# Start values of the PSUM-bank "emptied" semaphores and the output-store semaphores, with the wait thresholds that go with them

A Trainium2 kernel in raw Bass, reviewed for correctness before it was run.

## The reference

~~~python
import numpy as np
import jax
import jax.numpy as jnp
def _softmax(x, axis=-1):
    return jax.nn.softmax(x, axis=axis)
def _gelu(x):
    return jax.nn.gelu(x, approximate=True)
def _silu(x):
    return jax.nn.silu(x)
def _sigmoid(x):
    return jax.nn.sigmoid(x)
def _layernorm(x, axis=-1, eps=1e-5):
    m = jnp.mean(x, axis=axis, keepdims=True)
    v = jnp.var(x, axis=axis, keepdims=True)
    return (x - m) / jnp.sqrt(v + eps)
def _scatter_add(tgt, idx, src, axis=0):
    return tgt.at[idx].add(src)
def _segment_sum(src, seg, n):
    return jax.ops.segment_sum(src, seg, n)
kernel_name = 'mk_adj_preln_d4_adj_256_c9c8c5'
def setup_inputs(seed: int = 0):
    np.random.seed(seed)
    _w = jnp.asarray
    def _rec_inputs():
        import jax
        import jax.numpy as jnp
        _gk = jax.random.key(seed)
        x = 7.22e-05 + 1 * jax.random.normal(jax.random.fold_in(_gk, 1), (32, 512, 256), jnp.float32)
        _a = jax.random.bernoulli(jax.random.fold_in(_gk, 2), 0.0625, (32, 512, 512))
        _a = jnp.logical_or(_a, jnp.swapaxes(_a, -1, -2))
        _a = jnp.logical_or(_a, jnp.eye(512, dtype=bool))
        adj = _a.astype(jnp.int32)
        return x, adj
    x, adj = _rec_inputs()
    def _L0_gnn_setup():
        import jax, jax.numpy as jnp
        import numpy as np
        NEG_INF = -1000000000.0
        LEAKY_ALPHA = 0.2
        key = jax.random.key(seed)
        k1, k2, k3, k4 = jax.random.split(key, 4)
        B, N, Din, Dout = (16, 2048, 256, 256)
        h = jax.random.normal(k1, (B, N, Din), dtype=jnp.float32)
        adj = jax.random.randint(k2, (B, N, N), 0, 2, dtype=jnp.int32)
        W = jax.random.normal(k3, (Din, Dout), dtype=jnp.float32) * (1.0 / np.sqrt(Din))
        a = jax.random.normal(k4, (2 * Dout,), dtype=jnp.float32) * (1.0 / np.sqrt(2 * Dout))
        return {'h': h, 'adj': adj, 'W': W, 'a': a}
    _L0_gnn_all = _L0_gnn_setup()
    _L0_gnn_in = {k: v for k, v in _L0_gnn_all.items() if k in ('W', 'a', )}
    del _L0_gnn_all
    def _L1_gnn_setup():
        import math
        import jax, jax.numpy as jnp
        import numpy as np
        B, N, E, H = (1, 4096, 256, 8)
        D = E // H
        key = jax.random.key(seed)
        ks = jax.random.split(key, 10)
        s = 1.0 / math.sqrt(E)
        return {'x': jax.random.normal(ks[0], (B, N, E), dtype=jnp.float32), 'adjacency': jax.random.randint(ks[1], (B, N, N), 0, 2, dtype=jnp.int32), 'Wq': jax.random.normal(ks[2], (E, E), dtype=jnp.float32) * s, 'bq': jnp.zeros((E,), dtype=jnp.float32), 'Wk': jax.random.normal(ks[3], (E, E), dtype=jnp.float32) * s, 'bk': jnp.zeros((E,), dtype=jnp.float32), 'Wv': jax.random.normal(ks[4], (E, E), dtype=jnp.float32) * s, 'bv': jnp.zeros((E,), dtype=jnp.float32), 'Wo': jax.random.normal(ks[5], (E, E), dtype=jnp.float32) * s, 'bo': jnp.zeros((E,), dtype=jnp.float32)}
    _L1_gnn_all = _L1_gnn_setup()
    _L1_gnn_in = {k: v for k, v in _L1_gnn_all.items() if k in ('Wq', 'bq', 'Wk', 'bk', 'Wv', 'bv', 'Wo', 'bo', )}
    del _L1_gnn_all
    def _L2_gnn_setup():
        import jax, jax.numpy as jnp
        import numpy as np
        NEG_INF = -9000000000000000.0
        LEAKY_SLOPE = 0.2
        key = jax.random.key(seed)
        k1, k2, k3, k4, k5, k6 = jax.random.split(key, 6)
        B, N, D = (512, 200, 256)
        hidden = jax.random.normal(k1, (B, N, D), dtype=jnp.float32)
        adj = jax.random.randint(k2, (B, N, N), 0, 5, dtype=jnp.int32)
        a0 = jax.random.normal(k3, (D,), dtype=jnp.float32)
        a1 = jax.random.normal(k4, (D,), dtype=jnp.float32)
        a2 = jax.random.normal(k5, (D,), dtype=jnp.float32)
        a3 = jax.random.normal(k6, (D,), dtype=jnp.float32)
        return {'hidden': hidden, 'adj': adj, 'a0': a0, 'a1': a1, 'a2': a2, 'a3': a3}
    _L2_gnn_all = _L2_gnn_setup()
    _L2_gnn_in = {k: v for k, v in _L2_gnn_all.items() if k in ('a0', 'a1', 'a2', 'a3', )}
    del _L2_gnn_all
    def _L3_gnn_setup():
        import jax, jax.numpy as jnp
        import numpy as np
        NEG_INF = -1000000000.0
        LEAKY_SLOPE = 0.2
        key = jax.random.key(seed)
        k1, k2, k3, k4 = jax.random.split(key, 4)
        B, N, D_in, D_out = (8, 2048, 256, 256)
        x = jax.random.normal(k1, (B, N, D_in), dtype=jnp.float32)
        adj_matrix = jax.random.randint(k2, (B, N, N), 0, 2, dtype=jnp.int32)
        W = jax.random.normal(k3, (D_out, D_in), dtype=jnp.float32) / np.sqrt(D_in)
        a = jax.random.normal(k4, (1, 2 * D_out), dtype=jnp.float32) / np.sqrt(2 * D_out)
        return {'x': x, 'adj_matrix': adj_matrix, 'W': W, 'a': a}
    _L3_gnn_all = _L3_gnn_setup()
    _L3_gnn_in = {k: v for k, v in _L3_gnn_all.items() if k in ('W', 'a', )}
    del _L3_gnn_all
    return {
        "x": x,
        "adj": adj,
        "L0_gnn_W": _L0_gnn_in["W"],
        "L0_gnn_a": _L0_gnn_in["a"],
        "L1_gnn_Wq": _L1_gnn_in["Wq"],
        "L1_gnn_bq": _L1_gnn_in["bq"],
        "L1_gnn_Wk": _L1_gnn_in["Wk"],
        "L1_gnn_bk": _L1_gnn_in["bk"],
        "L1_gnn_Wv": _L1_gnn_in["Wv"],
        "L1_gnn_bv": _L1_gnn_in["bv"],
        "L1_gnn_Wo": _L1_gnn_in["Wo"],
        "L1_gnn_bo": _L1_gnn_in["bo"],
        "L2_gnn_a0": _L2_gnn_in["a0"],
        "L2_gnn_a1": _L2_gnn_in["a1"],
        "L2_gnn_a2": _L2_gnn_in["a2"],
        "L2_gnn_a3": _L2_gnn_in["a3"],
        "L3_gnn_W": _L3_gnn_in["W"],
        "L3_gnn_a": _L3_gnn_in["a"],
    }
def reference(x, adj, L0_gnn_W, L0_gnn_a, L1_gnn_Wq, L1_gnn_bq, L1_gnn_Wk, L1_gnn_bk, L1_gnn_Wv, L1_gnn_bv, L1_gnn_Wo, L1_gnn_bo, L2_gnn_a0, L2_gnn_a1, L2_gnn_a2, L2_gnn_a3, L3_gnn_W, L3_gnn_a):
    import jax
    import jax.numpy as jnp
    def _L0_gnn_ref(h, adj, W, a):
        import jax, jax.numpy as jnp
        import numpy as np
        NEG_INF = -1000000000.0
        LEAKY_ALPHA = 0.2
        Wh = jnp.einsum('bnd,de->bne', h, W)
        Dout = Wh.shape[-1]
        a1, a2 = (a[:Dout], a[Dout:])
        f_i = Wh @ a1
        f_j = Wh @ a2
        e = f_i[:, :, None] + f_j[:, None, :]
        e = jax.nn.leaky_relu(e, negative_slope=LEAKY_ALPHA)
        e = jnp.where(adj > 0, e, NEG_INF)
        alpha = jax.nn.softmax(e, axis=-1)
        out = jnp.einsum('bij,bjd->bid', alpha, Wh)
        return jax.nn.elu(out)
    def _L1_gnn_ref(x, adjacency, Wq, bq, Wk, bk, Wv, bv, Wo, bo):
        import math
        import jax, jax.numpy as jnp
        import numpy as np
        B, N, E, H = (1, 4096, 256, 8)
        D = E // H
        b, n, e = x.shape
        def heads(y):
            return y.reshape(b, n, H, D).transpose(0, 2, 1, 3)
        q = heads(x @ Wq.T + bq)
        k = heads(x @ Wk.T + bk)
        v = heads(x @ Wv.T + bv)
        scores = jnp.einsum('bhnd,bhmd->bhnm', q, k) / math.sqrt(D)
        mask = adjacency[:, None, :, :] == 0
        scores = jnp.where(mask, -jnp.inf, scores)
        w = jax.nn.softmax(scores, axis=-1)
        out = jnp.einsum('bhnm,bhmd->bhnd', w, v)
        out = out.transpose(0, 2, 1, 3).reshape(b, n, e)
        return out @ Wo.T + bo
    def _L2_gnn_ref(hidden, adj, a0, a1, a2, a3):
        import jax, jax.numpy as jnp
        import numpy as np
        NEG_INF = -9000000000000000.0
        LEAKY_SLOPE = 0.2
        def edge_score(a):
            s = jnp.einsum('bid,bjd->bij', hidden * a, hidden)
            return jax.nn.leaky_relu(s, LEAKY_SLOPE)
        e0, e1, e2, e3 = (edge_score(a0), edge_score(a1), edge_score(a2), edge_score(a3))
        alpha = jnp.where(adj == 1, e0, NEG_INF)
        alpha = jnp.where(adj == 2, e1, alpha)
        alpha = jnp.where(adj == 3, e2, alpha)
        alpha = jnp.where(adj == 4, e3, alpha)
        alpha = jax.nn.softmax(alpha, axis=-1)
        return jnp.matmul(alpha, hidden)
    def _L3_gnn_ref(x, adj_matrix, W, a):
        import jax, jax.numpy as jnp
        import numpy as np
        NEG_INF = -1000000000.0
        LEAKY_SLOPE = 0.2
        h = jnp.einsum('bnd,od->bno', x, W)
        D = h.shape[-1]
        a_left, a_right = (a[0, :D], a[0, D:])
        e = (h @ a_left)[:, :, None] + (h @ a_right)[:, None, :]
        e = jnp.where(e > 0, e, LEAKY_SLOPE * e)
        e = jnp.where(adj_matrix == 0, NEG_INF, e)
        alpha = jax.nn.softmax(e, axis=-1)
        return jnp.einsum('bij,bjd->bid', alpha, h)
    h = jnp.maximum(_layernorm(x, axis=-1), 0.0)
    x = x + _L0_gnn_ref(h, adj, L0_gnn_W, L0_gnn_a)
    h = jnp.maximum(_layernorm(x, axis=-1), 0.0)
    x = x + _L1_gnn_ref(h, adj, L1_gnn_Wq, L1_gnn_bq, L1_gnn_Wk, L1_gnn_bk, L1_gnn_Wv, L1_gnn_bv, L1_gnn_Wo, L1_gnn_bo)
    h = jnp.maximum(_layernorm(x, axis=-1), 0.0)
    x = x + _L2_gnn_ref(h, adj, L2_gnn_a0, L2_gnn_a1, L2_gnn_a2, L2_gnn_a3)
    h = jnp.maximum(_layernorm(x, axis=-1), 0.0)
    x = x + _L3_gnn_ref(h, adj, L3_gnn_W, L3_gnn_a)
    return x
_drawn_inputs = setup_inputs
def setup_inputs(seed=0):
    import zlib
    import numpy as np
    out = dict(_drawn_inputs(seed))
    spreads = {'L1_gnn_bq': (0.0, 0.8),
     'L1_gnn_bk': (0.0, 0.8),
     'L1_gnn_bv': (0.0, 0.1),
     'L1_gnn_bo': (0.0, 0.1)}
    factors = {'L3_gnn_a': 3.534}
    for name, (base, spread) in spreads.items():
        noise = np.random.default_rng([zlib.crc32(name.encode()), seed]).standard_normal(out[name].shape)
        drawn = base * np.exp(spread * noise) if base else spread * noise
        out[name] = jnp.asarray(drawn.astype(out[name].dtype))
    for name, factor in factors.items():
        out[name] = (out[name] * factor).astype(out[name].dtype)
    return out
~~~

## The kernel before

This version passed the check below.

Parts that the change does not touch are left out, as marked.

~~~python
from contextlib import ExitStack
import concourse.bass as bass
from concourse import mybir
P = 128
SLOTS = 2
F32 = mybir.dt.float32
F16 = mybir.dt.float16
BF16 = mybir.dt.bfloat16
I16 = mybir.dt.int16
I32 = mybir.dt.int32
ALU = mybir.AluOpType
ACT = mybir.ActivationFunctionType
AX = mybir.AxisListType.X
MAX = bass.bass_isa.ReduceOp.max
EPS = 1e-5
SLOPE = 0.2
EDGE_FILL = -9e15
MASKED = -1e30
LOWEST = -3e38
EDGE_TYPES = 4
LAYERS = 4
GAT = (0, 3)
class Signal:
    def __init__(self, nc, ctx, name, per_round):
        self.sem = ctx.enter_context(nc.semaphore(name))
        self.per_round = per_round
    def wait(self, engine, rnd, k):
        engine.wait_ge(self.sem, rnd * self.per_round + k)
    def wait_second(self, engine, rnd, k, sem, value):
        second_wait(engine, sem, value, self.sem, rnd * self.per_round + k)
def second_wait(engine, sem, value, round_sem, round_value):
    if not isinstance(round_value, int):
        round_value = engine.to_reg(round_value)
    engine.wait_ge(sem, value)
    engine.wait_ge(round_sem, round_value)
class Bank:
    def __init__(self, nc, ctx, index, tensor):
        self.tensor = tensor
        self.filled = ctx.enter_context(nc.semaphore(f"bank{index}_filled"))
        self.emptied = ctx.enter_context(nc.semaphore(f"bank{index}_emptied"))
        self.per_round = 0
def gnn_stack_kernel(nc, x, adj, W0, a0_vec, Wq, bq, Wk, bk, Wv, bv, Wo, bo,
                     e0, e1, e2, e3, W3, a3_vec, out):
    B, N, D = x.shape
    H = 8
    HD = D // H
    NT = N // P
    DC = D // P
    ROUNDS = B // SLOTS
    HPG = P // HD
    GROUPS = H // HPG
    ITEMS = SLOTS * H
    QK_SCALE = float(HD) ** -0.5
# ... lines 54 to 57 left out
    with ExitStack() as ctx:
        def sb(name, shape, dt):
            return ctx.enter_context(nc.sbuf_tensor(name, shape, dt))
        def sem(name):
            return ctx.enter_context(nc.semaphore(name))
# ... lines 63 to 122 left out
        banks = [Bank(nc, ctx, i, ctx.enter_context(nc.psum_tensor(f"bank{i}", [P, N], F32)))
                 for i in range(8)]
        RINGS = {"product": (0, 1, 2), "turned": (3, 4, 5), "mixed": (6, 7)}
# ... lines 126 to 160 left out
                            yield "product", ("scores", i, t)
                        if what == "turn":
                            yield "turned", ("probs", i, t)
                        if what == "mix":
                            yield "mixed", ("heads", i)
                        if what == "project":
                            for k in range(GROUPS):
                                yield "turned", ("rden", i, k)
                            for j in range(NT // 2):
                                yield "product", ("wo", i, j)
                if l == 2:
                    for c in range(EDGE_TYPES):
                        for s in slots:
                            for t in range(NT):
                                yield "product", ("edge", c, s, t)
                    for s in slots:
                        for j in range(NT):
                            yield "turned", ("eprobs", s, j)
                    for s in slots:
                        for t in range(NT):
                            yield "mixed", ("emix", s, t)
        place, used = {}, {name: 0 for name in RINGS}
        for name, key in fills():
            bank = banks[RINGS[name][used[name] % len(RINGS[name])]]
            used[name] += 1
            place[key] = (bank, bank.per_round)
            bank.per_round += 1
        def await_empty(pe, rnd, key):
            bank, nth = place[key]
            pe.wait_ge(bank.emptied, rnd * bank.per_round + nth)
            return bank.tensor
        def await_filled(engine, rnd, key):
            bank, nth = place[key]
            engine.wait_ge(bank.filled, rnd * bank.per_round + nth + 1)
            return bank.tensor
        def await_chain_and_filled(engine, rnd, key, links):
            bank, nth = place[key]
            second_wait(engine, dve_chain, links, bank.filled, rnd * bank.per_round + nth + 1)
            return bank.tensor
        def await_read(engine, rnd, keys):
            last = {}
            for key in keys:
                bank, nth = place[key]
                last[id(bank)] = bank, nth
            for bank, nth in last.values():
                engine.wait_ge(bank.emptied, rnd * bank.per_round + nth + 1)
        def filled(key):
            return place[key][0].filled
        def emptied(key):
            return place[key][0].emptied
        def hT_keys(l, s):
            return [("hT", l, s, k) for k in range(DC)]
        consts_in = sem("consts_in")
        consts_made = sem("consts_made")
        consts_chain = sem("consts_chain")
        setup_filled = sem("setup_filled")
        setup_emptied = sem("setup_emptied")
        setup_done = sem("setup_done")
        x_in = [Signal(nc, ctx, f"x_in{s}", 16) for s in slots]
        adj_in_sem = [Signal(nc, ctx, f"adj_in_sem{s}", 16) for s in slots]
        stored = [Signal(nc, ctx, f"stored{s}", 16) for s in slots]
        adj_ready = Signal(nc, ctx, "adj_ready", SLOTS)
        adj_used = Signal(nc, ctx, "adj_used", SLOTS)
        var_ready = Signal(nc, ctx, "var_ready", LAYERS * SLOTS)
        norm_ready = Signal(nc, ctx, "norm_ready", LAYERS * SLOTS)
        h_ready = Signal(nc, ctx, "h_ready", LAYERS * SLOTS)
        gm_ready = Signal(nc, ctx, "gm_ready", 2 * SLOTS)
        gmax_ready = Signal(nc, ctx, "gmax_ready", 2 * SLOTS)
        rows_ready = Signal(nc, ctx, "rows_ready", 2 * SLOTS)
        outer_ready = Signal(nc, ctx, "outer_ready", 2 * SLOTS * NT)
        gat_probs = Signal(nc, ctx, "gat_probs", 2 * SLOTS)
        elu_out = Signal(nc, ctx, "elu_out", SLOTS)
        split_ready = Signal(nc, ctx, "split_ready", SLOTS * 2 * GROUPS)
        STACKED = 2 * GROUPS * HPG * 4 * 16
        stacked = [Signal(nc, ctx, f"stacked{s}", STACKED) for s in slots]
# ... lines 236 to 247 left out
        CONST_DMAS = 5 + 1 + 4 + 2 + 2 * GROUPS + EDGE_TYPES * DC
        block = ctx.enter_context(nc.Block())
        @block.sync
        def _(sp):
            def const(dst, src):
                sp.dma_start(dst, src).then_inc(consts_in, 16)
            def row(v, lo_, size):
                return v[lo_:lo_ + size].rearrange("(o d) -> o d", o=1).partition_broadcast(P).squeeze(1)
# ... lines 256 to 270 left out
                for k in range(DC):
                    const(edge_a[:, c, k:k + 1], a[k * P:(k + 1) * P].rearrange("(p o) -> p o", o=1))
            for s in slots:
                sp.dma_start(xs[:, s], x_nodes[s]).then_inc(x_in[s].sem, 16)
                sp.dma_start(adj_in[:, s], adj_rows[s]).then_inc(adj_in_sem[s].sem, 16)
            def one_round(rnd, last):
                for s in slots:
                    for f in range(2 * GROUPS):
                        split_ready.wait(sp, rnd, s * 2 * GROUPS + f + 1)
                        keys, gr = divmod(f, GROUPS)
                        stack = (qs, ks)[keys]
                        for quarter, part in enumerate(((hi, lo, hi, lo), (hi, hi, lo, lo))[keys]):
                            for hh in range(HPG):
                                sp.dma_start(stack[HD * quarter:HD * (quarter + 1), s, gr * HPG + hh],
                                             part[HD * hh:HD * (hh + 1), s, f]).then_inc(stacked[s].sem, 16)
                if not last:
                    for s in slots:
                        adj_ready.wait(sp, rnd, s + 1)
                        sp.dma_start(adj_in[:, s], adj_rows[rnd * SLOTS + (SLOTS + s)]).then_inc(adj_in_sem[s].sem, 16)
                for s in slots:
                    await_read(sp, rnd, [("gat", LAYERS - 1, s, t) for t in range(NT)])
                    sp.dma_start(out_nodes[rnd * SLOTS + s], hs[:, s]).then_inc(stored[s].sem, 16)
                    if not last:
                        sp.dma_start(xs[:, s], x_nodes[rnd * SLOTS + (SLOTS + s)]).then_inc(x_in[s].sem, 16)
            if ROUNDS > 1:
                with sp.Fori(0, ROUNDS - 1) as rnd:
                    one_round(rnd, False)
            one_round(ROUNDS - 1, True)
            for s in slots:
                stored[s].wait(sp, ROUNDS - 1, 16)
        @block.gpsimd
        def _(pool):
            nc.gpsimd.memset(ident[:, :], 0.0).then_inc(consts_chain, 1)
            nc.gpsimd.memset(identb[:, :], 0.0).then_inc(consts_chain, 1)
            nc.gpsimd.memset(ones[:, :], 1.0).then_inc(consts_made, 1)
            nc.gpsimd.memset(minus_half[:, :], -0.5).then_inc(consts_made, 1)
            for s in slots:
                nc.gpsimd.memset(wh[:, s, :, D:D + 1], 1.0).then_inc(consts_made, 1)
            pool.wait_ge(consts_chain, 2)
            for m in (ident, identb):
                nc.gpsimd.affine_select(out=m[:, :], in_=m[:, :], compare_op=ALU.not_equal, fill=1.0, base=0,
                                        pattern=[[-1, P]], channel_multiplier=1).then_inc(consts_made, 1)
            pool.wait_ge(setup_done, 2)
            def clamp_adjacency(rnd):
                for s in slots:
                    adj_in_sem[s].wait_second(pool, rnd, 16, consts_chain, 2)
                    adj_used.wait_second(pool, rnd, s + 1, consts_chain, 2)
                    nc.gpsimd.tensor_scalar(adjc[:, s].rearrange("p t n -> p (t n)"),
                                            adj_in[:, s].rearrange("p t n -> p (t n)"),
                                            5.0, -1.0, ALU.min, ALU.max).then_inc(adj_ready.sem, 1)
            def normalise(rnd, l, s):
                nonlocal links
                var_ready.wait(pool, rnd, l * SLOTS + s + 1)
                nc.gpsimd.tensor_tensor(rstd[:, s], veps[:, s], minus_half[:, :], ALU.pow).then_inc(pool_chain, 1)
                links += 1
                pool.wait_ge(pool_chain, links)
                nc.gpsimd.tensor_tensor(shift[:, s], negm[:, s], rstd[:, s], ALU.mult).then_inc(norm_ready.sem, 1)
            def one_round(rnd, last):
                nonlocal links
                links = 0
                pool.sem_clear(pool_chain)
                for l in range(LAYERS):
# ... lines 333 to 339 left out
                    if l == 1:
                        for s in slots:
                            h_ready.wait(pool, rnd, l * SLOTS + s + 1)
                            nc.gpsimd.tensor_tensor(xs[:, s], xs[:, s], bo_bc[:, :].unsqueeze(1).to_broadcast([P, NT, D]),
                                                    ALU.add).then_inc(bo_added.sem, 1)
                        for s in slots:
                            bank, nth = place[("scores", s * H + H - 1, NT - 1)]
                            second_wait(pool, consts_chain, 2, bank.filled, rnd * bank.per_round + nth + 1)
                            nc.gpsimd.memset(edge[s], EDGE_FILL).then_inc(edge_cleared.sem, 1)
                if not last:
                    clamp_adjacency(rnd + 1)
            links = 0
            pool.sem_inc(adj_used.sem, SLOTS)
            clamp_adjacency(0)
            if ROUNDS > 1:
                with pool.Fori(0, ROUNDS - 1) as rnd:
                    one_round(rnd, False)
            one_round(ROUNDS - 1, True)
        @block.scalar
        def _(act):
            act.wait_ge(consts_in, CONST_DMAS * 16)
            nc.scalar.mul(qk_bias[:, 0:GROUPS], qk_bias[:, 0:GROUPS], QK_SCALE).then_inc(setup_done, 1)
            act.wait_ge(setup_done, 2)
            def copy_out(rnd, key, dst, src=lambda bank: bank[:, :]):
                bank = await_filled(act, rnd, key)
                nc.scalar.copy(dst, src(bank)).then_inc(emptied(key), 1)
            def features(rnd, l, s):
                norm_ready.wait(act, rnd, l * SLOTS + s + 1)
                if l == 0:
                    stored[s].wait(act, rnd, 0)
                for t in range(NT):
                    last = nc.scalar.activation(hs[:, s, t], xs[:, s, t], ACT.Relu, bias=shift[:, s, t:t + 1],
                                                scale=rstd[:, s, t:t + 1])
                last.then_inc(h_ready.sem, 1)
            def gat(rnd, l):
                gi = GAT.index(l)
                for s in slots:
                    for j in range(NT // 2):
                        copy_out(rnd, ("wh", l, s, j), wh[:, s, 2 * j:2 * j + 2, 0:D],
                                 lambda bank: bank[:, :].rearrange("p (a d) -> p a d", a=2))
                for s in slots:
                    await_read(act, rnd, [("f", l, s)])
                    nc.scalar.activation(bcol[:, s], g[:, s], ACT.Exp, bias=ngmax[:, s, 0:1])
                    nc.scalar.activation(dcol[:, s], g[:, s], ACT.Exp, bias=ngmax[:, s, 1:2], scale=SLOPE)
                    nc.scalar.activation(z_hi[s], z_hi[s], ACT.Exp, scale=SLOPE - 1.0)
                    nc.scalar.activation(z_lo[s], z_lo[s], ACT.Exp, scale=1.0 - SLOPE).then_inc(rows_ready.sem, 1)
                    rows_ready.wait(act, rnd, gi * SLOTS + s + 1)
                    for j in range(NT):
                        nc.scalar.activation(pT[:, s, j], z_lo[s], ACT.Copy,
                                             scale=bcol[:, s, j:j + 1]).then_inc(outer_ready.sem, 1)
                if l == 0:
                    for s in slots:
                        await_read(act, rnd, [("gat", l, s, t) for t in range(NT)])
                        nc.scalar.activation(elu_exp[s], elu_exp[s], ACT.Exp).then_inc(elu_out.sem, 1)
            def attention(rnd):
                for s in slots:
                    for f in range(2 * GROUPS):
                        key = ("qk", s, f)
                        bank = await_filled(act, rnd, key)
                        if s * 2 * GROUPS + f >= 2:
                            split_ready.wait(act, rnd, s * 2 * GROUPS + f - 1)
                        nc.scalar.activation(qf[:, f % 2], bank[:, :], ACT.Identity, bias=qk_bias[:, f:f + 1],
                                             scale=QK_SCALE if f < GROUPS else 1.0).then_inc(emptied(key), 1)
                for i in range(ITEMS + 2):
                    for t in range(NT):
                        if 1 <= i < ITEMS + 1:
                            s, h = divmod(i - 1, H)
                            if t == 0:
                                scores_ready.wait(act, rnd, i)
                            last = nc.scalar.activation(ring[:, (i - 1) % 3, t], ring[:, (i - 1) % 3, t], ACT.Exp,
                                                        bias=negmax[:, s, h, t:t + 1], accum_out=den[:, s, t, h:h + 1])
                            if t == NT - 1:
                                last.then_inc(probs_ready.sem, 1)
                        if i >= 2 and t % 2 == 1:
                            if (i - 2) // HPG:
                                await_filled(act, rnd, ("heads", (i - 2) // HPG - 1))
                            copy_out(rnd, ("probs", i - 2, t), pT[:, (i - 2) % HPG, t])
                    if i >= 2 and (i - 2) % HPG == HPG - 1:
                        s, gr = divmod((i - 2) // HPG, GROUPS)
                        copy_out(rnd, ("heads", s * GROUPS + gr), hT[:, s, gr])
            def edges(rnd):
                for c in range(EDGE_TYPES):
                    for s in slots:
                        if c == 0:
                            await_read(act, rnd, hT_keys(2, s))
                        if c >= 2:
                            await_filled(act, rnd, ("edge", c - 2, s, NT - 1))
                        for k in range(DC):
                            last = nc.scalar.activation(ha[s][:, c % 2, k], hT[:, s, k], ACT.Copy,
                                                        scale=edge_a[:, c, k:k + 1])
                        last.then_inc(ha_ready.sem, 1)
                for s in slots:
                    edge_ready.wait(act, rnd, s + 1)
                    for t in range(NT):
                        last = nc.scalar.activation(edge[s][:, t], edge[s][:, t], ACT.Exp, bias=edge_neg[:, s, t:t + 1],
                                                    accum_out=edge_den[:, s, t:t + 1])
                    last.then_inc(edge_probs.sem, 1)
                for s in slots:
                    for j in range(1, NT, 2):
                        copy_out(rnd, ("eprobs", s, j), pT[:, s, j])
            with act.Fori(0, ROUNDS) as rnd:
                for s in slots:
                    for j in range(NT // 2):
                        copy_out(rnd, ("adj", s, j), adjT[:, s, 2 * j:2 * j + 2],
                                 lambda bank: bank[:, :].bitcast(BF16).rearrange("p (a n) -> p a n", a=2))
                for l in range(LAYERS):
                    for s in slots:
                        features(rnd, l, s)
                    for s in slots:
                        copy_out(rnd, ("hT", l, s, 1), hT[:, s, 1])
                    if l in GAT:
                        gat(rnd, l)
                    if l == 1:
                        attention(rnd)
                    if l == 2:
                        edges(rnd)
        @block.vector
        def _(dve):
            links = 0
            def link(instruction):
                nonlocal links
                links += 1
                instruction.then_inc(dve_chain, 1)
                dve.wait_ge(dve_chain, links)
            raw = [ring[:, k // 2, 2 * (k % 2)].rearrange("p (c d) -> p c d", c=DC) for k in range(5)]
            dve.wait_ge(consts_in, CONST_DMAS * 16)
            dve.wait_ge(consts_made, 4 + SLOTS)
            for k, dst in enumerate((wqT, wkT, wvT, woT, w3T)):
                for c in range(DC):
                    n = k * DC + c
                    dve.wait_ge(setup_filled, n + 1)
                    nc.vector.tensor_copy(dst[:, c], banks[n % 2].tensor[:, 0:D]).then_inc(setup_emptied, 1)
            dve.wait_ge(setup_emptied, 5 * DC)
            junk = hT[:, 0].rearrange("p k (a d) -> p (k a) d", a=2)
# ... lines 474 to 483 left out
            def statistics(rnd, l, s):
                if l == 0:
                    x_in[s].wait(dve, rnd, 16)
                for t in range(NT):
                    last = nc.vector.bn_stats(stats[:, s, t], xs[:, s, t])
# ... lines 489 to 494 left out
            def gat(rnd, l):
# ... lines 496 to 504 left out
                for s in slots:
                    gmax_ready.wait(dve, rnd, gi * SLOTS + s + 1)
                    nc.vector.tensor_scalar(ngmax[:, s, 0:1], gmax[:, s], -1.0, None, ALU.mult)
                    nc.vector.tensor_scalar(ngmax[:, s, 1:2], gmax[:, s], -SLOPE, None, ALU.mult)
# ... lines 509 to 511 left out
                    nc.vector.tensor_scalar(z_hi[s], bank[:, :], gmax[:, s], 0.0, ALU.add,
                                            ALU.max).then_inc(emptied(key), 1)
                for s in slots:
                    rows_ready.wait(dve, rnd, gi * SLOTS + s + 1)
                    for j in range(NT):
                        outer_ready.wait(dve, rnd, (gi * SLOTS + s) * NT + j + 1)
                        last = nc.vector.scalar_tensor_tensor(out=pT[:, s, j], in0=z_hi[s], scalar=dcol[:, s, j:j + 1],
                                                              in1=pT[:, s, j], op0=ALU.mult, op1=ALU.max)
# ... lines 520 to 527 left out
                for s in slots:
                    gat_residual(rnd, l, s)
                    if l == 0:
                        elu_out.wait(dve, rnd, s + 1)
                        link(nc.vector.tensor_tensor(xs[:, s], xs[:, s], elu_exp[s], ALU.add))
                        statistics(rnd, 1, s)
            def gat_residual(rnd, l, s):
                for t in range(NT):
# ... lines 536 to 538 left out
                    if l == 0:
                        nc.vector.tensor_scalar(elu_pos[s][:, t], bank[:, 0:D], rcp[:, s, t:t + 1], 0.0, ALU.mult, ALU.max)
                        nc.vector.tensor_scalar(elu_exp[s][:, t], bank[:, 0:D], rcp[:, s, t:t + 1], 0.0, ALU.mult,
                                                ALU.min).then_inc(emptied(key), 1)
                    else:
                        nc.vector.scalar_tensor_tensor(out=hs[:, s, t], in0=bank[:, 0:D], scalar=rcp[:, s, t:t + 1],
                                                       in1=xs[:, s, t], op0=ALU.mult, op1=ALU.add).then_inc(emptied(key), 1)
                if l == 0:
                    await_read(dve, rnd, [("gat", l, s, t) for t in range(NT)])
                    link(nc.vector.scalar_tensor_tensor(out=xs[:, s], in0=elu_pos[s], scalar=-1.0, in1=xs[:, s],
                                                        op0=ALU.add, op1=ALU.add))
            def attention(rnd):
                for s in slots:
                    adj_ready.wait(dve, rnd, s + 1)
                    link(nc.vector.tensor_scalar(mask[:, s], adjc[:, s], 0.0, MASKED, ALU.is_equal, ALU.mult))
                    for f in range(2 * GROUPS):
# ... lines 555 to 558 left out
                    for j in range(NT // 2):
                        key = ("v", s, j)
                        bank = await_filled(dve, rnd, key)
                        nc.vector.tensor_tensor(wh[:, s, 2 * j:2 * j + 2, 0:D],
                                                bank[:, :].rearrange("p (a d) -> p a d", a=2),
                                                bv_bc[:, :].unsqueeze(1).to_broadcast([P, 2, D]),
                                                ALU.add).then_inc(emptied(key), 1)
                masks_made = links
                for i in range(ITEMS + 2):
                    for t in range(NT):
                        if i < ITEMS:
# ... lines 570 to 574 left out
                            last = nc.vector.tensor_tensor_reduce(out=ring[:, i % 3, t], in0=bank[:, :],
                                                                  in1=mask[:, s, t], scale=1.0, scalar=LOWEST,
                                                                  op0=ALU.add, op1=ALU.max,
                                                                  accum_out=rowmax[:, s, t, h:h + 1])
                            last.then_inc(emptied(key), 1)
                        if i >= 2 and t % 2 == 0:
                            if (i - 2) // HPG:
                                await_filled(dve, rnd, ("heads", (i - 2) // HPG - 1))
                            key = ("probs", i - 2, t)
                            bank = await_filled(dve, rnd, key)
                            nc.vector.tensor_copy(pT[:, (i - 2) % HPG, t], bank[:, :]).then_inc(emptied(key), 1)
                    if i < ITEMS:
                        await_read(dve, rnd, [("scores", i, t) for t in range(NT)])
# ... lines 588 to 591 left out
            def project(rnd, s):
                probs_ready.wait(dve, rnd, (s + 1) * H)
                link(nc.vector.scalar_tensor_tensor(out=den[:, s], in0=rowmax[:, s], scalar=MASKED / 2, in1=den[:, s],
                                                    op0=ALU.is_ge, op1=ALU.mult))
# ... lines 596 to 598 left out
                for gr in range(GROUPS):
                    await_read(dve, rnd, [("heads", s * GROUPS + gr)])
                    key = ("rden", s, gr)
                    bank = await_filled(dve, rnd, key)
                    nc.vector.tensor_tensor(hT[:, s, gr], hT[:, s, gr], bank[:, :], ALU.mult).then_inc(emptied(key), 1)
                bo_added.wait(dve, rnd, s + 1)
                for j in range(NT // 2):
                    key = ("wo", s, j)
                    bank = await_filled(dve, rnd, key)
                    nc.vector.tensor_tensor(xs[:, s, 2 * j:2 * j + 2], xs[:, s, 2 * j:2 * j + 2],
                                            bank[:, :].rearrange("p (a d) -> p a d", a=2), ALU.add).then_inc(emptied(key), 1)
                await_read(dve, rnd, [("wo", s, j) for j in range(NT // 2)])
                statistics(rnd, 2, s)
            def edges(rnd):
                for c in range(EDGE_TYPES):
                    for s in slots:
                        link(nc.vector.tensor_scalar(mask[:, s].bitcast(I16), adjc[:, s], float(c + 1), None, ALU.is_equal))
                        if c == EDGE_TYPES - 1:
                            dve.sem_inc(adj_used.sem, 1)
                        if c == 0:
                            edge_cleared.wait(dve, rnd, s + 1)
                        for t in range(NT):
                            key = ("edge", c, s, t)
                            bank = await_chain_and_filled(dve, rnd, key, links)
                            nc.vector.copy_predicated(edge[s][:, t], mask[:, s, t].bitcast(I16),
                                                      bank[:, :]).then_inc(emptied(key), 1)
                for s in slots:
                    await_read(dve, rnd, [("edge", EDGE_TYPES - 1, s, t) for t in range(NT)])
# ... lines 627 to 632 left out
                for s in slots:
                    for j in range(0, NT, 2):
                        key = ("eprobs", s, j)
                        bank = await_filled(dve, rnd, key)
                        nc.vector.tensor_copy(pT[:, s, j], bank[:, :]).then_inc(emptied(key), 1)
                for s in slots:
                    edge_probs.wait(dve, rnd, s + 1)
                    link(nc.vector.reciprocal(rcp[:, s], edge_den[:, s]))
                    for t in range(NT):
                        key = ("emix", s, t)
                        bank = await_filled(dve, rnd, key)
                        nc.vector.scalar_tensor_tensor(out=xs[:, s, t], in0=bank[:, 0:D], scalar=rcp[:, s, t:t + 1],
                                                       in1=xs[:, s, t], op0=ALU.mult, op1=ALU.add).then_inc(emptied(key), 1)
                    await_read(dve, rnd, [("emix", s, t) for t in range(NT)])
                    statistics(rnd, 3, s)
            with dve.Fori(0, ROUNDS) as rnd:
                links = 0
                dve.sem_clear(dve_chain)
                for s in slots:
                    statistics(rnd, 0, s)
                for l in range(LAYERS):
                    for s in slots:
                        key = ("hT", l, s, 0)
                        bank = await_filled(dve, rnd, key)
                        nc.vector.tensor_copy(hT[:, s, 0], bank[:, :]).then_inc(emptied(key), 1)
                    if l in GAT:
                        gat(rnd, l)
# ... lines 660 to 664 left out
        def _(pe):
            pe.wait_ge(consts_in, CONST_DMAS * 16)
            pe.wait_ge(consts_made, 4 + SLOTS)
            raw = [ring[:, k // 2, 2 * (k % 2)].rearrange("p (c d) -> p c d", c=DC) for k in range(5)]
            for k in range(5):
                for c in range(DC):
                    n = k * DC + c
                    if n >= 2:
                        pe.wait_ge(setup_emptied, n - 1)
                    for r in range(DC):
                        last = nc.tensor.transpose(banks[n % 2].tensor[:, r * P:(r + 1) * P],
                                                   raw[k][:, r, c * P:(c + 1) * P], ident[:, :])
                    last.then_inc(setup_filled, 1)
            pe.wait_ge(setup_done, 2)
            def turn(rnd, key, src):
                bank = await_empty(pe, rnd, key)
                for t in range(NT):
                    last = nc.tensor.transpose(bank[:, t * P:(t + 1) * P], src(t), ident[:, :])
                last.then_inc(filled(key), 1)
            def product(rnd, key, width, terms):
                bank = await_empty(pe, rnd, key)
                for a, sums in enumerate(terms):
                    for n, (lhsT, rhs) in enumerate(sums):
# ... lines 688 to 693 left out
            def gat(rnd, l):
                gi = GAT.index(l)
                for s in slots:
                    await_read(pe, rnd, hT_keys(l, s))
                    product(rnd, ("f", l, s), N, [[(f_rep[:, gi, k], hT[:, s, k]) for k in range(DC)]])
                    for j in range(NT // 2):
                        project_nodes(rnd, ("wh", l, s, j), s, j, (w0, w3T)[gi])
                for s in slots:
                    gat_probs.wait(pe, rnd, gi * SLOTS + s + 1)
                    for t in range(NT):
                        product(rnd, ("gat", l, s, t), D + 1,
                                [[(pT[:, s, j, t * P:(t + 1) * P], wh[:, s, j]) for j in range(NT)]])
            def attention(rnd):
                for s in slots:
                    await_read(pe, rnd, hT_keys(1, s))
                    for f in range(2 * GROUPS):
                        w, gr = (wqT, wkT)[f // GROUPS], f % GROUPS
# ... lines 711 to 713 left out
                for what, i, t in attention_order():
                    if what == "scores":
                        s, h = divmod(i, H)
                        if h == 0 and t == 0:
                            stacked[s].wait(pe, rnd, STACKED)
                        product(rnd, ("scores", i, t), N, [[(qs[:, s, h, t * P:(t + 1) * P], ks[:, s, h])]])
                    if what == "turn":
                        if t == 0:
                            probs_ready.wait(pe, rnd, i + 1)
                        turn(rnd, ("probs", i, t), lambda q: ring[:, i % 3, q, t * P:(t + 1) * P])
                    if what == "mix":
                        s, gr = divmod(i, GROUPS)
                        key = ("heads", i)
                        bank = await_empty(pe, rnd, key)
                        await_read(pe, rnd, [("probs", i * HPG + hh, q) for hh in range(HPG) for q in range(NT)])
                        if gr == 0:
                            await_read(pe, rnd, [("v", s, j) for j in range(NT // 2)])
                        for q in range(NT):
                            for hh in range(HPG):
                                e = (gr * HPG + hh) * HD
                                last = nc.tensor.matmul(bank[hh * HD:(hh + 1) * HD, :], wh[:, s, q, e:e + HD], pT[:, hh, q],
                                                        start=(q == 0), stop=(q == NT - 1))
                        last.then_inc(filled(key), 1)
                    if what == "project":
                        rden_ready.wait(pe, rnd, i + 1)
                        for k in range(GROUPS):
                            turn(rnd, ("rden", i, k), lambda q: hs[:, i, q, k * P:(k + 1) * P])
                        await_read(pe, rnd, [("rden", i, k) for k in range(GROUPS)])
                        for j in range(NT // 2):
                            project_nodes(rnd, ("wo", i, j), i, j, woT)
            def edges(rnd):
                for c in range(EDGE_TYPES):
                    for s in slots:
                        if c == 0:
                            await_read(pe, rnd, hT_keys(2, s))
                        ha_ready.wait(pe, rnd, c * SLOTS + s + 1)
                        for t in range(NT):
                            product(rnd, ("edge", c, s, t), N,
                                    [[(ha[s][:, c % 2, k, t * P:(t + 1) * P], hT[:, s, k]) for k in range(DC)]])
                for s in slots:
                    edge_probs.wait(pe, rnd, s + 1)
                    for j in range(NT):
                        turn(rnd, ("eprobs", s, j), lambda q: edge[s][:, q, j * P:(j + 1) * P])
                for s in slots:
                    await_read(pe, rnd, [("eprobs", s, j) for j in range(NT)])
                    for t in range(NT):
                        product(rnd, ("emix", s, t), D,
                                [[(pT[:, s, j, t * P:(t + 1) * P], hs[:, s, j]) for j in range(NT)]])
            with pe.Fori(0, ROUNDS) as rnd:
                for s in slots:
                    adj_ready.wait(pe, rnd, s + 1)
                    for j in range(NT // 2):
                        key = ("adj", s, j)
                        bank = await_empty(pe, rnd, key)[:, :].bitcast(BF16)
                        for a in range(2):
                            for t in range(NT):
                                last = nc.tensor.transpose(bank[:, a * N + t * P:a * N + (t + 1) * P],
                                                           adjc[:, s, t, (2 * j + a) * P:(2 * j + a + 1) * P], identb[:, :])
                        last.then_inc(filled(key), 1)
                for l in range(LAYERS):
                    for s in slots:
                        h_ready.wait(pe, rnd, l * SLOTS + s + 1)
                        for k in range(DC):
                            turn(rnd, ("hT", l, s, k), lambda q: hs[:, s, q, k * P:(k + 1) * P])
                    if l in GAT:
                        gat(rnd, l)
                    if l == 1:
                        attention(rnd)
                    if l == 2:
                        edges(rnd)
_INS = ["x", "adj", "L0_gnn_W", "L0_gnn_a", "L1_gnn_Wq", "L1_gnn_bq", "L1_gnn_Wk", "L1_gnn_bk", "L1_gnn_Wv", "L1_gnn_bv",
        "L1_gnn_Wo", "L1_gnn_bo", "L2_gnn_a0", "L2_gnn_a1", "L2_gnn_a2", "L2_gnn_a3", "L3_gnn_W", "L3_gnn_a"]
def kernel(**inputs):
    import numpy as np
    import concourse.bacc as bacc
    from concourse.bass_utils import run_bass_kernel_spmd
    nc = bacc.Bacc("TRN2", target_bir_lowering=False, num_devices=1)
    arrays, args = {}, []
    for name in _INS:
# ... lines 793 to 796 left out
        args.append(nc.dram_tensor(f"in_{name}", a.shape, mybir.dt.from_np(a.dtype), kind="ExternalInput").ap())
    out = nc.dram_tensor("out", inputs["x"].shape, F32, kind="ExternalOutput").ap()
# ... lines 799 to 802 left out
~~~

## The change

The change gives every PSUM bank one initial credit on `emptied`, and each slot one initial credit on `stored`. The consumer posts the credit once before its round loop: the tensor engine for the banks, the scalar engine for the stores. All thresholds on those semaphores move up by one, so the first pass waits for a real credit instead of a count of zero. The dataflow and the order of work in each round stay as they were.

~~~diff
--- before.py
+++ after.py
@@ -186,9 +186,9 @@
             place[key] = (bank, bank.per_round)
             bank.per_round += 1
         def await_empty(pe, rnd, key):
             bank, nth = place[key]
-            pe.wait_ge(bank.emptied, rnd * bank.per_round + nth)
+            pe.wait_ge(bank.emptied, rnd * bank.per_round + nth + 1)
             return bank.tensor
         def await_filled(engine, rnd, key):
             bank, nth = place[key]
             engine.wait_ge(bank.filled, rnd * bank.per_round + nth + 1)
@@ -202,9 +202,9 @@
             for key in keys:
                 bank, nth = place[key]
                 last[id(bank)] = bank, nth
             for bank, nth in last.values():
-                engine.wait_ge(bank.emptied, rnd * bank.per_round + nth + 1)
+                engine.wait_ge(bank.emptied, rnd * bank.per_round + nth + 2)
         def filled(key):
             return place[key][0].filled
         def emptied(key):
             return place[key][0].emptied
@@ -296,9 +296,9 @@
                 with sp.Fori(0, ROUNDS - 1) as rnd:
                     one_round(rnd, False)
             one_round(ROUNDS - 1, True)
             for s in slots:
-                stored[s].wait(sp, ROUNDS - 1, 16)
+                stored[s].wait(sp, ROUNDS - 1, 16 + 1)
         @block.gpsimd
         def _(pool):
             nc.gpsimd.memset(ident[:, :], 0.0).then_inc(consts_chain, 1)
             nc.gpsimd.memset(identb[:, :], 0.0).then_inc(consts_chain, 1)
@@ -365,9 +365,9 @@
                 nc.scalar.copy(dst, src(bank)).then_inc(emptied(key), 1)
             def features(rnd, l, s):
                 norm_ready.wait(act, rnd, l * SLOTS + s + 1)
                 if l == 0:
-                    stored[s].wait(act, rnd, 0)
+                    stored[s].wait(act, rnd, 1)
                 for t in range(NT):
                     last = nc.scalar.activation(hs[:, s, t], xs[:, s, t], ACT.Relu, bias=shift[:, s, t:t + 1],
                                                 scale=rstd[:, s, t:t + 1])
                 last.then_inc(h_ready.sem, 1)
@@ -436,8 +436,10 @@
                     last.then_inc(edge_probs.sem, 1)
                 for s in slots:
                     for j in range(1, NT, 2):
                         copy_out(rnd, ("eprobs", s, j), pT[:, s, j])
+            for s in slots:
+                act.sem_inc(stored[s].sem, 1)
             with act.Fori(0, ROUNDS) as rnd:
                 for s in slots:
                     for j in range(NT // 2):
                         copy_out(rnd, ("adj", s, j), adjT[:, s, 2 * j:2 * j + 2],
@@ -758,8 +760,10 @@
                     await_read(pe, rnd, [("eprobs", s, j) for j in range(NT)])
                     for t in range(NT):
                         product(rnd, ("emix", s, t), D,
                                 [[(pT[:, s, j, t * P:(t + 1) * P], hs[:, s, j]) for j in range(NT)]])
+            for bank in banks:
+                pe.sem_inc(bank.emptied, 1)
             with pe.Fori(0, ROUNDS) as rnd:
                 for s in slots:
                     adj_ready.wait(pe, rnd, s + 1)
                     for j in range(NT // 2):
~~~

## The check

The check is the build for the chip, then a run in the instruction-level simulator with its race detector on. The run must end, and the outputs must be finite and agree with the reference within bounds. The ways it can end:

A. it passes
B. a data race: two accesses to the same memory (SBUF, PSUM or DRAM) that nothing orders, a PSUM bank conflict among them
C. a semaphore race: a wait that different increments can meet, or an increment or clear that is not ordered with a wait and can change what the wait sees
D. deadlock or hang: instructions wait on each other for ever, whether the build finds the cycle, the simulator stops, or the run times out
E. NaN or inf turns up in an output or on the way
F. wrong values: finite, but they differ from the reference by more than the check allows
G. a read of memory that was never written or still holds another tile's data, or an access out of bounds
H. the build refuses the kernel: no space, an operand or instruction that the hardware rules do not allow, or a check of the builder such as low-precision accumulation
I. the chip stops the program with an error

## The review, before the run

The change touches nine or more semaphores and no data. What matters is whether every threshold moved with its start value, and whether the new increments are ordered with the waits.

**`bank.emptied`: thresholds.** The visible waits on it are in two helpers.
- `await_empty` now waits for `rnd * bank.per_round + nth + 1`. Before fill `nth` of round `rnd`, exactly `rnd * per_round + nth` releases must have happened, plus the one credit. In round 0, fill 0 waits for 1, which the tensor engine has posted itself.
- `await_read` waits for `nth + 2`: the credit, `nth` earlier releases and this one. An unshifted `nth + 1` would be met before the read of fill `nth` and would race, but it has been shifted.
- The `bank.filled` waits, including the gpsimd one before `memset(edge[s], EDGE_FILL)` and the one in `await_chain_and_filled`, use a semaphore that got no credit. They rightly stay at `+ 1`.
- Setup reuses banks 0 and 1 but counts on `setup_filled` and `setup_emptied`, so the credit does not mix with it.

**`bank.emptied`: order of the increments.** `pe.sem_inc(bank.emptied, 1)` runs for all eight banks, once, before `pe.Fori`.
- A scalar or vector release of a bank needs `filled`. That needs a tensor-engine fill, which comes after `await_empty` has seen the credit.
- The chain is therefore credit, fill 0, release 0, fill 1, and so on. No release can stand in for the credit, and no early `await_read` on another engine can be met by a wrong subset.
- Releases already came from both the scalar and the vector engine on one bank (`probs`, `eprobs`), so mixed incrementers are not new.

**`stored[s]`.** `Signal` has `per_round` 16, and each round issues one store per slot.
- The scalar engine posts 1 and waits for `rnd * 16 + 1`. Round 0 needs 1, which is its own credit.
- Round 1 needs 17, which is the credit plus all 16 completions of round 0's store. So `hs[:, s]` is not rewritten by `Relu` while the DMA still reads it. A threshold of 16 would have been one completion short.
- With `ROUNDS = 32 / 2 = 16`, the final sync wait is `15 * 16 + 16 + 1 = 257`. Sixteen stores give 256, plus the credit, so the last store has landed.
- The first DMA increment of `stored[s]` comes after `await_read` on the last GAT layer. That depends on `h_ready` of the same round, which the scalar engine signals after its credit and its round-0 wait. The DMA cannot meet the wait for 1.
- Only one store per slot semaphore is in flight before the next threshold, so partial completions of a later DMA cannot fill the count.

**Least trusted place.** `act.sem_inc(stored[s].sem, 1)` puts an engine increment on a DMA semaphore. The Trainium skill's page "DMA: Bandwidth & Descriptors" advises a dedicated semaphore that is zero at its first DMA use, with waits at multiples of 16. Here the first DMA finds 1, and the waits are at 1, 17, 33 and so on. By arithmetic each threshold is still a full sum. A tool that enforced the advice literally would refuse or flag it, but no line shown suggests one does.

**Deadlock.** Every raised threshold has its credit posted unconditionally, before the loop, by an engine that waits on nothing later to reach it. The tensor engine reaches its credits after `setup_done`, as it reached the loop before.

**Builder.** `sem_inc` on an engine handle is already used by `pool` and `dve`. The thresholds keep the form `rnd * constant + constant`, so `second_wait` and the register use are unaffected.

**Data.** Buffers, shapes, dtypes and numerics are unchanged from a version that passed.

**Remaining doubt.** A hidden line that waits on `emptied` directly, outside the helpers, would be off by one. Every visible reader goes through the helpers.

Chances: A 0.80, B 0.03, C 0.06, D 0.04, E 0.005, F 0.01, G 0.005, H 0.04, I 0.01.

Forecast: A

## The result

The version passed the check.

## Which parts matter

Each of these was run through the same check:

- the change without its part at lines 190 to 190 (from `pe.wait_ge(bank.emptied, rnd * bank.per_round + nth)`) of the kernel before: failed with a data race ("PsumBankConflict: PSUM bank conflict (core 0): PE WRITE(bank3) and the earlier Activation READ(bank3) both use PSUM bank 3, partitions 0-31, and nothing orders them: the earlier instruction is Activation instruction #2 and engine PE is only synchronized with Activation instructions through #1. Two engines may not access one 2048-byte PSUM bank within the same 32-partition quadrant at the same time, reads included and whether or not their bytes overlap (here partitions 0-127 on Activation and 0-127 on PE): the bank is one single-ported RAM per partition a")
- the change without its part at lines 206 to 206 (from `engine.wait_ge(bank.emptied, rnd * bank.per_round + nth + 1)`) of the kernel before: read memory that it had not written, or went out of bounds ("RuntimeError: Attempt to read data for sbuf tensor wh (id: 9) accessed memory that's uninitialized")
- the change without its part at lines 300 to 300 (from `stored[s].wait(sp, ROUNDS - 1, 16)`) of the kernel before: failed with a semaphore race ("SemaphoreRace: SP (I-434) waits for semaphore $126 stored0 >= 256, which can be met part-way through SP (I-429) (incremented it to 257): on hardware the wait may pass before all of it has landed.")

## Why

The change adds one start credit to ten semaphores, `emptied` for eight banks and `stored` for two slots. It raises every visible threshold on them by one. It holds because the credits and thresholds moved together, and because no ordinary increment can arrive before the credit. Three runs that each left one threshold unraised all failed.

**Filling a bank.** The tensor engine posts `pe.sem_inc(bank.emptied, 1)` for every bank before its loop. `await_empty` then waits for `rnd * bank.per_round + nth + 1`.
- Fill 0 of round 0 needs only the credit. Fill 1 needs 2, the credit plus the release of fill 0.
- With the old threshold, fill 1 needs 1, which the credit already supplies, so this wait no longer holds it back from a bank still being read.
- The run without this part shows that: "PE WRITE(bank3) and the earlier Activation READ(bank3)", with nothing ordering the two.

**Reading what a release announces.** `await_read` waits for `rnd * bank.per_round + nth + 2`: the credit, `nth` earlier releases and the release of fill `nth`.
- With `nth + 1`, the credit replaces the last of these, so a consumer can go on before the copy out of PSUM has written its destination.
- The run without this part stopped with "Attempt to read data for sbuf tensor wh (id: 9) accessed memory that's uninitialized". In layer 0 the feature columns of `wh` are written by the scalar engine's `copy_out` for the `"wh"` keys, which releases the bank.
- Which instruction read `wh` too early is not settled. The message names none, and some vector-engine lines of `gat` are left out.

**The credit comes first.** A release of a bank needs `filled`, and `filled` needs a tensor-engine fill that has passed `await_empty`. In round 0 that needs the credit. So the value after release `nth` is always `rnd * per_round + nth + 2`, and an early release cannot pose as the credit. The `filled` semaphores got no credit, and their thresholds rightly stay.

**The output stores.** Each slot has one store per round, worth 16, and 32 / 2 = 16 rounds. The total is 1 + 16 × 16 = 257, and the last sync wait, `stored[s].wait(sp, ROUNDS - 1, 16 + 1)`, asks for 15 × 16 + 17 = 257.
- At 256 it is met by the credit and 255 of the 256 store increments.
- The run without this part says so: "stored0 >= 256, which can be met part-way through SP (I-429) (incremented it to 257)".

**Reusing `hs`.** `stored[s].wait(act, rnd, 1)` asks for 17 in round 1: the credit and all 16 increments of round 0's store. Left at 0, it would ask for 16, one completion short, while `Relu` is about to overwrite `hs[:, s]`.

**The credits themselves.** Without `pe.sem_inc(bank.emptied, 1)`, fill 0 would wait for 1 with no earlier release possible, so the kernel should hang (not run). Without `act.sem_inc(stored[s].sem, 1)`, the scalar engine's first `features` should wait for ever: the store that could raise the count depends on that round's features (not run).

The evidence does not isolate the `features` threshold or either credit loop. Uses of these semaphores in left-out lines are covered only by the passing run.

## On a chip

The Trainium skill's page "DMA: Bandwidth & Descriptors" says that a DMA semaphore should be dedicated, must be 0 at first DMA use and should be waited on at multiples of 16, while here `stored` starts at 1 and is waited on at 1, 17 and so on up to 257. By the counts in the code each threshold is still a full sum, but the simulator pass does not show what a chip does with such a start value. No chip run is shown.

## The review in hindsight

The forecast was right. The deciding step was to separate the thresholds from the order of the increments: first it counted each wait against credit plus releases, then it showed that "No release can stand in for the credit", because a release needs a fill and a fill needs the credit. It also checked that `filled` got no credit and that its thresholds should stay. The sum `15 * 16 + 16 + 1 = 257` is the number that the run on the last sync wait turns on.

Two small imprecisions remain. "The change touches nine or more semaphores" could have been exact: eight banks and `SLOTS = 2` stores make ten. The review also said an unshifted `await_read` "would race"; the mechanism was right, but the run reported it as a read of uninitialised `wh`. On a buffer's first use, a wait that passes too early can surface that way.

Its doubt about a DMA semaphore that does not start at 0 was fair, and the check did not object.

## What to carry to other kernels

When a semaphore's start value moves, list every wait on it, in each helper and each last wait after a loop, and check that all moved by the same amount; here three thresholds, left back one at a time, each broke the kernel. Then show that the start credit precedes every ordinary increment, so that one cannot stand in for the other. A start credit on a DMA semaphore departs from the rule quoted above that it be 0 at first DMA use, and no chip run here backs it. Where a DMA semaphore is waited on, compute the final total: a threshold one below it can be met part-way through the last transfer. One off-by-one can show up as a bank conflict, an uninitialised read or a semaphore race, depending on which wait is short.
